# A change to a kernel

A Trainium2 kernel in raw Bass. Each change is traced through the code before it is run; then its result is given, and at the end why.

## The inputs

From the reference program:

~~~python
kernel_name = 'mk_cond_seq_d2_seqx_r2_886ad0'
~~~

The reference program's inputs, by name, type and shape:

~~~text
x: float32 [8, 512, 512]
cond_2048: float32 [8, 1024]
mask_BxS_ik0: int32 [8, 512]
mask_BxSx1_fk1: float32 [8, 512, 1]
L0_cond_norm_scale: float32 [512]
L0_cond_norm_bias: float32 [512]
L0_cond_Wq: float32 [512, 512]
L0_cond_bq: float32 [512]
L0_cond_Wk: float32 [512, 512]
L0_cond_bk: float32 [512]
L0_cond_Wv: float32 [512, 512]
L0_cond_bv: float32 [512]
L0_cond_film_emb_W: float32 [1024, 1024]
L0_cond_film_emb_b: float32 [1024]
L0_cond_film_norm_scale: float32 [512]
L0_cond_film_norm_bias: float32 [512]
L0_cond_film_out_W: float32 [512, 512]
L0_cond_film_out_b: float32 [512]
L1_cond_ln_w: float32 [512]
L1_cond_ln_b: float32 [512]
L1_cond_Wq: float32 [512, 512]
L1_cond_bq: float32 [512]
L1_cond_Wk: float32 [512, 512]
L1_cond_bk: float32 [512]
L1_cond_Wv: float32 [512, 512]
L1_cond_bv: float32 [512]
L1_cond_W_emb: float32 [1024, 1024]
L1_cond_b_emb: float32 [1024]
L1_cond_ln2_w: float32 [512]
L1_cond_ln2_b: float32 [512]
L1_cond_W_out: float32 [512, 512]
L1_cond_b_out: float32 [512]
~~~

## The kernel

This version passes the check below. Parts that the changes do not touch are left out, as marked.

~~~python
from contextlib import ExitStack
import concourse.bass as bass
from concourse import mybir
F32 = mybir.dt.float32
F32R = mybir.dt.float32r
I32 = mybir.dt.int32
ALU = mybir.AluOpType
ACT = mybir.ActivationFunctionType
AX_X = mybir.AxisListType.X
P = 128
BATCHES, SEQ, DIM, EMB = 8, 512, 512, 1024
TILES = SEQ // P
CHUNKS = DIM // P
EMB_CHUNKS = EMB // P
LAYERS = 2
HEADS = (16, 8)
ITERS = LAYERS * BATCHES
EPS = 1e-5
MASKED_0 = -1e30
MASKED_1 = -1e6
Q, K, V, O = range(4)
SPLIT_ORDER = (K, V, Q, O)
FILM_PARTS = 4
RAW_PARTS = ([("weights", 0, m) for m in (K, V, Q)] + [("film", 0, n) for n in range(FILM_PARTS)]
             + [("weights", 0, O)] + [("film", 1, n) for n in range(FILM_PARTS)]
             + [("weights", 1, m) for m in SPLIT_ORDER])
VCOLS = P + 2
BCOLS = P + 4
GROUP = 256
PARAMS = 5 * CHUNKS + 2 * CHUNKS
LN_SCALE, LN_BIAS, BK, FILM_SCALE, FILM_BIAS, FILM_EMB_BIAS = (r * CHUNKS for r in range(6))
def build_program(nc, a, out):
    with ExitStack() as ctx:
        def sb(name, shape, dt=F32):
            return ctx.enter_context(nc.sbuf_tensor(name, shape, dt))
        def sem(name):
            return ctx.enter_context(nc.semaphore(name))
        x_mid = nc.dram_tensor("x_between_layers", [BATCHES, SEQ, DIM], F32).ap()
        def rows(ap, b):
            return ap[b, :, :].rearrange("(p t) d -> p t d", t=TILES) if isinstance(b, int) else \
                ap[bass.ds(b, 1), :, :].rearrange("a (p t) d -> (a p) t d", t=TILES)
        source = (a["x"], x_mid)
        target = (x_mid, out)
        w_high = [sb(f"w_high_{n}", [P, CHUNKS, DIM], F32R) for n in "qkvo"]
        w_low = [sb(f"w_low_{n}", [P, CHUNKS, DIM], F32R) for n in "qkvo"]
        raw = sb("raw_weights", [P, 2 * CHUNKS, DIM])
# ... lines 47 to 68 left out
        xT = sb("xT", [P, 2, SEQ])
        xT_high = sb("xT_high", [P, CHUNKS, SEQ], F32R)
        xT_low = sb("xT_low", [P, CHUNKS, SEQ], F32R)
# ... lines 72 to 89 left out
        gate = sb("gate", [P, 2, SEQ])
        gT_high = sb("gT_high", [P, CHUNKS, SEQ], F32R)
        gT_low = sb("gT_low", [P, CHUNKS, SEQ], F32R)
# ... lines 93 to 96 left out
        psum_t = ctx.enter_context(nc.psum_tensor("psum_t", [P, 2, CHUNKS, P], F32))
        psum_w = ctx.enter_context(nc.psum_tensor("psum_w", [P, 2, DIM], F32))
        psum_k = ctx.enter_context(nc.psum_tensor("psum_k", [P, TILES, DIM], F32))
# ... lines 100 to 104 left out
        def y_psum_of(t):
            at = CHUNKS * (t % 2)
            return quads[:, at:at + CHUNKS, :]
# ... lines 108 to 112 left out
        film_high_ready, film_low_ready, film_used, film_copied, film_turned, film_step = (
            sem("film_high_ready"), sem("film_low_ready"), sem("film_used"), sem("film_copied"),
            sem("film_turned"), sem("film_step"))
# ... lines 116 to 118 left out
        w_high_ready, w_low_ready = sem("w_high_ready"), sem("w_low_ready")
# ... lines 120 to 122 left out
        xT_psum, xT_ready, xT_high_ready, xT_low_ready = (
            sem("xT_psum"), sem("xT_ready"), sem("xT_high_ready"), sem("xT_low_ready"))
        k_psum, k_max_done, k_max_turned, k_top_step, k_shift_ready, k_shift_spread, k_shift_rows_ready, k_shifted, k_exp_ready = (
            sem("k_psum"), sem("k_max_done"), sem("k_max_turned"), sem("k_top_step"),
            sem("k_shift_ready"), sem("k_shift_spread"), sem("k_shift_rows_ready"), sem("k_shifted"), sem("k_exp_ready"))
        v_psum, v_ready, v_masks_ready = sem("v_psum"), sem("v_ready"), sem("v_masks_ready")
        q_psum, q_biased, q_max_done, q_shifted, q_exp_ready = (
            sem("q_psum"), sem("q_biased"), sem("q_max_done"), sem("q_shifted"), sem("q_exp_ready"))
# ... lines 131 to 136 left out
        yT_psum, gate_ready, g_high_ready, g_low_ready = (
            sem("yT_psum"), sem("gate_ready"), sem("g_high_ready"), sem("g_low_ready"))
        o_psum, res_loaded, res_biased, o_added, stored = (
            sem("o_psum"), sem("res_loaded"), sem("res_biased"), sem("o_added"), sem("stored"))
# ... lines 141 to 144 left out
        MASK_STEPS = 6
        HEAD_BLOCK_PIECES = sum(2 + 2 * (h // CHUNKS) for h in HEADS)
        ATT_STEPS = 3 + CHUNKS
        FILM_STEPS = 6
        block = ctx.enter_context(nc.Block())
        def film_slot(layer, part):
            n = RAW_PARTS.index(("film", layer, part))
            return raw[:, n % 2 * CHUNKS:(n % 2 + 1) * CHUNKS, :], raw_loaded[n % 2], 16 * (n // 2 + 1)
        FILM_AT = (O, K)
        def wait_apart(eng, semaphore, value):
            eng.wait_ge(semaphore, value)
            eng.sem_inc(waits_passed, 1)
        def run_iterations(eng, iteration, output_stage):
            for layer in range(LAYERS):
                first, last = layer * BATCHES, layer * BATCHES + BATCHES - 1
                iteration(layer, first, first > 0, True)
                with eng.Fori(first + 1, last) as i:
                    iteration(layer, i, True, True)
                iteration(layer, last, True, last + 1 < ITERS)
            output_stage(LAYERS - 1, ITERS - 1)
        def fixed(i, value):
            return isinstance(i, int) and i == value
        def residual_of(j):
            return x_in if fixed(j, ITERS - 1) else x_res
        LAST_0, FIRST_1 = BATCHES - 1, BATCHES
        @block.sync
        def _(sp):
            def key(layer, name):
                return a[("L0_cond_", "L1_cond_")[layer] + name]
# ... lines 174 to 189 left out
            def load_x(i, layer):
                if layer:
                    sp.wait_ge(stored, 16 * (i - BATCHES + 1))
                sp.dma_start(x_in[:, :, :], rows(source[layer], i - BATCHES * layer)).then_inc(x_loaded, 16)
            def load_bias(layer, m, to, loaded):
                sp.dma_start(to, key(layer, BIAS_NAMES[layer][m]).partition_broadcast(P)).then_inc(loaded, 16)
            def load_params(layer):
                at = 0
                for name in PARAM_NAMES[layer]:
                    n = a[name].shape[0] // P
                    sp.dma_start(param_in[at:at + n, layer, :], a[name].rearrange("(c p) -> c p", p=P))\
                      .then_inc(params_loaded[layer], 16)
                    at += n
# ... lines 203 to 218 left out
            def iteration(layer, i, with_output, with_next):
                if fixed(i, FIRST_1):
                    load_raw(15)
                if with_next:
                    sp.wait_ge(xT_psum, CHUNKS * (i + 1))
                    load_x(i + 1, 1 if fixed(i, LAST_0) else layer)
                else:
                    sp.wait_ge(xT_psum, CHUNKS * ITERS)
                    sp.dma_start(x_in[:, :, :], rows(source[layer], i - BATCHES * layer)).then_inc(last_res_loaded, 16)
                if fixed(i, 0):
                    for n in range(3, 10):
                        load_raw(n)
                if with_output:
                    load_residual(0 if fixed(i, FIRST_1) else layer, i - 1)
                if fixed(i, LAST_0):
                    for n in range(10, 15):
                        load_raw(n)
                    sp.wait_ge(q_biased, TILES * BATCHES)
                    load_bias(1, Q, bias_q[:, :], bias_q_loaded)
                    sp.wait_ge(att_built, BATCHES)
                    load_bias(1, V, bias_v_row, bias_v_loaded)
                if with_output:
                    store(0 if fixed(i, FIRST_1) else layer, i - 1)
                if fixed(i, FIRST_1):
                    sp.wait_ge(res_biased, TILES * BATCHES)
                    load_bias(1, O, bias_o[:, :], bias_o_loaded)
            def load_residual(layer, j):
                sp.dma_start(x_res[:, :, :], rows(source[layer], j - BATCHES * layer)).then_inc(res_loaded, 16)
            def store(layer, j):
                sp.wait_ge(o_added, TILES * (j + 1))
                sp.dma_start(rows(target[layer], j - BATCHES * layer), x_res[:, :, :]).then_inc(stored, 16)
                wait_apart(sp, stored, 16 * (j + 1))
            def output_stage(layer, j):
                for t in range(TILES):
                    sp.wait_ge(o_added, TILES * j + t + 1)
                    sp.dma_start(rows(target[layer], j - BATCHES * layer)[:, t, :], residual_of(j)[:, t, :])\
                      .then_inc(last_stored, 16)
            run_iterations(sp, iteration, output_stage)
            sp.wait_ge(stored, 16 * (ITERS - 1))
            sp.wait_ge(last_stored, 16 * TILES)
        @block.tensor
        def _(pe):
            def split_product(dst, lhs_high, lhs_low, rhs_high, rhs_low, before=None):
                for c in range(CHUNKS):
                    if before is not None:
                        before(c)
                    for n, (lhs, rhs) in enumerate(((lhs_high, rhs_high), (lhs_high, rhs_low), (lhs_low, rhs_high))):
                        last = pe.matmul(dst, lhs(c), rhs[:, c, :], start=(c == 0 and n == 0),
                                         stop=(c == CHUNKS - 1 and n == 2))
                return last
            def project(dst, t, m, before=None):
                return split_product(dst, lambda c: xT_high[:, c, t * P:(t + 1) * P],
                                     lambda c: xT_low[:, c, t * P:(t + 1) * P], w_high[m], w_low[m], before)
            def weights_split(layer, n):
                pe.wait_ge(w_high_ready, CHUNKS * (4 * layer + n + 1))
                pe.wait_ge(w_low_ready, CHUNKS * (4 * layer + n + 1))
            def film_part(layer, part):
                pe.wait_ge(film_low_ready, CHUNKS * (FILM_PARTS * layer + part + 1))
                if part == 0:
                    if layer:
                        pe.wait_ge(gate_ready, CHUNKS * LAST_0)
                    else:
                        pe.wait_ge(xT_ready, CHUNKS)
                    pe.wait_ge(emb_parts_ready, 2)
                if part == 2:
                    pe.wait_ge(film_copied, 2 * layer + 1)
                for c in range(CHUNKS):
                    for weights in (w_high, w_low):
                        first, last = part % 2 == c == 0 and weights is w_high, part % 2 and c == CHUNKS - 1
                        mm = pe.matmul(film_rows_psum, emb_parts[:, part % 2 * CHUNKS + c, :],
                                       weights[FILM_AT[layer]][:, c, :], start=first,
                                       stop=bool(last and weights is w_low))
                mm.then_inc(film_used, 1)
            def turn_film(layer):
                pe.wait_ge(film_copied, 2 * layer + 2)
                for c in range(2 * CHUNKS):
                    mm = pe.transpose(film_psum[:, c, :], film_rows[:, c * P:(c + 1) * P],
                                      ident[0:2 * BATCHES, 0:2 * BATCHES])
                mm.then_inc(film_turned, 1)
            def turn_x(i, c):
                if c == 0:
                    pe.wait_ge(xn_ready, TILES * (i + 1))
                if c >= 2:
                    pe.wait_ge(xT_ready, CHUNKS * i + c - 1)
                elif not fixed(i, 0):
                    pe.wait_ge(qT_ready, TILES * (i - 1) + c + 3)
                for t in range(TILES):
                    mm = pe.transpose(psum_t[:, c % 2, t, :], x_in[:, t, c * P:(c + 1) * P], ident[:, :])
                mm.then_inc(xT_psum, 1)
            def turn_y(j, c):
                if c == 0:
                    pe.wait_ge(yn_ready, TILES * (j + 1))
                if c < 2:
                    pe.wait_ge(xT_ready, CHUNKS * (min(j + 2, ITERS) if isinstance(j, int) else j + 2) - 1 + c)
                else:
                    pe.wait_ge(gate_ready, CHUNKS * j + c - 1)
                for t in range(TILES):
                    mm = pe.transpose(psum_t[:, c % 2, t, :], y[:, t, c * P:(c + 1) * P], ident[:, :])
                mm.then_inc(yT_psum, 1)
            def out_projection(layer, j, t, alone=False):
                def gate_split(c):
                    pe.wait_ge(g_low_ready, CHUNKS * j + c + 1)
                if t == 0:
                    weights_split(layer, 3)
                if t >= 2 or alone:
                    pe.wait_ge(o_added, TILES * j + t - 1)
                else:
                    pe.wait_ge(q_biased, TILES * (j + 1) + t + 3)
                split_product(psum_w[:, t % 2, :], lambda c: gT_high[:, c, t * P:(t + 1) * P],
                              lambda c: gT_low[:, c, t * P:(t + 1) * P], w_high[O], w_low[O],
                              gate_split if t == 0 else None).then_inc(o_psum, 1)
            def output_stage(layer, j):
                for c in range(CHUNKS):
                    turn_y(j, c)
                for t in range(TILES):
                    out_projection(layer, j, t, alone=True)
            def turn_params(layer):
                pe.wait_ge(params_loaded[layer], 16 * len(PARAM_NAMES[layer]))
                pe.transpose(psum_w[:, layer, 0:PARAMS], param_in[:, layer, :], ident[0:PARAMS, 0:PARAMS])\
                  .then_inc(params_turned, 1)
            def turn_condition():
                pe.wait_ge(emb_silu, 1)
                for c in range(EMB_CHUNKS):
                    mm = pe.transpose(psum_w[:, 1, P + c * BATCHES:P + (c + 1) * BATCHES],
                                      emb[:, c * P:(c + 1) * P], ident[0:BATCHES, 0:BATCHES])
                mm.then_inc(emb_turned, 1)
            pe.wait_ge(consts_step, 3)
            turn_params(0)
# ... lines 347 to 350 left out
            def iteration(layer, i, with_output, with_next):
                with_film, layer_film = fixed(i, 0) or fixed(i, LAST_0), int(fixed(i, LAST_0))
                def k_ready(c):
                    if fixed(i, 0):
                        pe.wait_ge(w_low_ready, c + 1)
                    pe.wait_ge(xT_low_ready, CHUNKS * i + c + 1)
                if fixed(i, FIRST_1):
                    weights_split(1, 0)
                for t in range(TILES):
                    if not fixed(i, 0):
                        if t == 0:
                            pe.wait_ge(y_ready, TILES * (i - 1) + 3)
                        if t == 2:
                            pe.wait_ge(y_ready, TILES * i)
                    if with_output and t == 3:
                        turn_y(i - 1, 0)
                        turn_y(i - 1, 1)
                    project(psum_k[:, t, :], t, K, k_ready if t == 0 else None).then_inc(k_psum, 1)
                def v_projection(t):
                    if t >= 2:
                        pe.wait_ge(v_ready, TILES * i + t - 1)
                    elif t == 1 and fixed(i, 0):
                        pe.wait_ge(emb_parts_ready, 2)
                    project(psum_w[:, t % 2, :], t, V).then_inc(v_psum, 1)
                if fixed(i, layer * BATCHES):
                    weights_split(layer, 1)
                if fixed(i, 0):
# ... lines 378 to 390 left out
                for c in range(CHUNKS):
                    mm = pe.transpose(psum_t[:, 0, c, :], k_max[:, c * P:(c + 1) * P], ident[:, :])
                mm.then_inc(k_max_turned, 1)
                v_projection(2)
                pe.wait_ge(k_shift_ready, i + 1)
                pe.matmul(psum_t[:, 0, :, :].rearrange("p c n -> p (c n)"), ones[:, :],
                          k_shift[:, :, :].rearrange("p c n -> p (c n)"), start=True, stop=True)\
                  .then_inc(k_shift_spread, 1)
                v_projection(3)
                if with_film:
                    film_part(layer_film, 0)
                if fixed(i, layer * BATCHES):
                    weights_split(layer, 2)
                for t in range(TILES):
                    if t < 2:
                        pe.wait_ge(v_ready, TILES * i + t + 3)
                    else:
                        pe.wait_ge(q_biased, TILES * i + t - 1)
                    project(psum_w[:, t % 2, :], t, Q).then_inc(q_psum, 1)
                    if with_film and t == 2:
                        film_part(layer_film, 1)
                pe.wait_ge(k_exp_ready, TILES * (i + 1))
                pe.wait_ge(v_ready, TILES * (i + 1))
                pe.wait_ge(v_masks_ready, 2 * (i + 1))
                for g in range(CHUNKS):
                    for t in range(TILES):
                        mm = pe.matmul(att_psum[:, g, 0:VCOLS], k_exp[:, t, g * P:(g + 1) * P], v[:, t, g, :],
                                       start=(t == 0), stop=(t == TILES - 1))
                mm.then_inc(att_done, 1)
                if with_film:
                    film_part(layer_film, 2)
                def turn_att():
                    pe.wait_ge(att_built, i + 1)
                    for g in range(CHUNKS):
                        mm = pe.transpose(att_turned_psum[:, g, :], att_of[layer][:, g, 0:P], ident[:, :])
                    mm.then_inc(att_turned, 1)
# ... lines 427 to 442 left out
                def attend(t):
                    pe.wait_ge(qT_ready, TILES * i + t + 1)
                    if t == 0:
                        pe.wait_ge(att_ready, i + 1)
                    if t >= 2:
                        pe.wait_ge(y_ready, TILES * i + t - 1)
                    for g in range(CHUNKS):
                        mm = pe.matmul(y_psum_of(t)[:, g, 0:BCOLS], qT[:, t, g, :], att_of[layer][:, g, :],
                                       start=True, stop=True)
                    mm.then_inc(y_psum, 1)
# ... lines 453 to 482 left out
                    turn_x(i + 1, 3)
                attend(3)
                if not with_next:
                    for t in range(1, TILES):
                        out_projection(out_layer, i - 1, t)
            run_iterations(pe, iteration, output_stage)
        @block.vector
        def _(dve):
# ... lines 491 to 500 left out
            def next_xn(i):
                dve.wait_ge(x_scale_done, 2 * (i + 1))
                dve.wait_ge(x_moments_done, TILES * (i + 1))
                for t in range(TILES):
                    dve.tensor_scalar(x_in[:, t, :], x_in[:, t, :], x_moments[:, t, 0:1], x_rstd[:, t:t + 1],
                                      ALU.subtract, ALU.mult).then_inc(xn_ready, 1)
            def split_weights(layer, n):
                m = SPLIT_ORDER[n]
                slot = RAW_PARTS.index(("weights", layer, m)) % 2
                for c in range(CHUNKS):
                    dve.wait_ge(w_high_ready, CHUNKS * (4 * layer + n) + c + 1)
                    dve.tensor_tensor(w_low[m][:, c, :], raw[:, slot * CHUNKS + c, :], w_high[m][:, c, :],
                                      ALU.subtract).then_inc(w_low_ready, 1)
            def v_bias_blocks(layer):
                dve.wait_ge(bias_v_loaded, 16 * (layer + 1))
                dve.wait_ge(head_blocks_ready, HEAD_BLOCK_PIECES)
                dve.tensor_tensor(bias_v[:, :, :], bias_v[:, :, :],
                                  head_blocks[layer][:, :].unsqueeze(1).to_broadcast([P, CHUNKS, P]), ALU.mult)\
                   .then_inc(bias_v_ready, 1)
# ... lines 520 to 522 left out
            def copy_params(layer):
                dve.wait_ge(params_turned, layer + 1)
                dve.tensor_copy(params[:, layer, :], psum_w[:, layer, 0:PARAMS]).then_inc(params_ready, 1)
            next_xn(0)
            copy_params(0)
            split_weights(0, 0)
            dve.wait_ge(masks_loaded, 32)
            m0, m1 = slice(0, BATCHES), slice(BATCHES, ITERS)
            dve.memset(sum_mask[:, m1, :], 1.0).then_inc(masks_step, 1)
            dve.tensor_scalar(k_mask[:, m0, :], masked_in[:, :, :], 1.0, MASKED_0,
                              ALU.is_equal, ALU.mult).then_inc(masks_step, 1)
            dve.tensor_scalar(v_mask[:, m0, :], masked_in[:, :, :], 1.0, None, ALU.not_equal).then_inc(masks_step, 1)
            dve.tensor_scalar(sum_mask[:, m0, :], masked_in[:, :, :], 1.0, None, ALU.not_equal).then_inc(masks_step, 1)
            dve.tensor_scalar(k_mask[:, m1, :], v_mask[:, m1, :], -1.0, 1.0, ALU.mult, ALU.add).then_inc(masks_step, 1)
            dve.wait_ge(masks_step, 5)
            dve.tensor_scalar(k_mask[:, m1, :], k_mask[:, m1, :], MASKED_1, None, ALU.mult).then_inc(masks_step, 1)
            dve.wait_ge(masks_step, MASK_STEPS)
            split_weights(0, 1)
            def split_film(layer, part):
                slot = film_slot(layer, part)[0]
                for c in range(CHUNKS):
                    done = CHUNKS * (FILM_PARTS * layer + part) + c + 1
                    dve.wait_ge(film_high_ready, done)
                    dve.tensor_tensor(w_low[FILM_AT[layer]][:, c, :], slot[:, c, :], w_high[FILM_AT[layer]][:, c, :],
                                      ALU.subtract)\
                       .then_inc(film_low_ready, 1)
            def copy_film_rows(layer, half):
                dve.wait_ge(film_used, FILM_PARTS * layer + 2 * half + 2)
                dve.tensor_copy(film_rows[:, half * DIM:(half + 1) * DIM], film_rows_psum).then_inc(film_copied, 1)
            def film(layer):
                at = slice(layer * BATCHES, (layer + 1) * BATCHES)
                scale = film_scale[:, at, :].rearrange("p b c -> p c b")
                shift = film_shift[:, at, :].rearrange("p b c -> p c b")
                def param(r):
                    return params[:, layer, r:r + CHUNKS].unsqueeze(2).to_broadcast([P, CHUNKS, BATCHES])
                steps = FILM_STEPS * layer
                dve.wait_ge(film_turned, layer + 1)
                dve.tensor_reduce(film_sums[:, :, :], film_psum.rearrange("p c (h b) -> p c b h", h=2), AX_X, ALU.add)\
                   .then_inc(film_step, 1)
                dve.wait_ge(film_step, steps + 1)
                dve.tensor_tensor(scale, film_sums[:, 0:CHUNKS, :], param(FILM_EMB_BIAS), ALU.add).then_inc(film_step, 1)
                dve.wait_ge(film_step, steps + 2)
                dve.scalar_tensor_tensor(out=shift, in0=scale, scalar=1.0, in1=param(FILM_BIAS),
                                         op0=ALU.add, op1=ALU.mult).then_inc(film_step, 1)
                dve.wait_ge(film_step, steps + 3)
                dve.scalar_tensor_tensor(out=scale, in0=scale, scalar=1.0, in1=param(FILM_SCALE),
                                         op0=ALU.add, op1=ALU.mult).then_inc(film_step, 1)
                dve.tensor_tensor(shift, shift, film_sums[:, CHUNKS:2 * CHUNKS, :], ALU.add).then_inc(film_step, 1)
                dve.wait_ge(film_step, steps + 5)
                dve.tensor_tensor(shift, shift, param(FILM_EMB_BIAS + CHUNKS), ALU.add).then_inc(film_step, 1)
            def normalise_y(j):
                dve.wait_ge(y_scale_done, 2 * (j + 1))
                dve.wait_ge(y_moments_done, TILES * (j + 1))
                for t in range(TILES):
                    dve.tensor_scalar(y[:, t, :], y[:, t, :], y_moments[:, t, 0:1], y_rstd[:, t:t + 1],
                                      ALU.subtract, ALU.mult).then_inc(yn_ready, 1)
            def split_gate(j, c):
                dve.wait_ge(g_high_ready, CHUNKS * j + c + 1)
                dve.tensor_tensor(gT_low[:, c, :], gate[:, c % 2, :], gT_high[:, c, :], ALU.subtract)\
                   .then_inc(g_low_ready, 1)
            def add_residual(j, t):
                dve.wait_ge(o_psum, TILES * j + t + 1)
                dve.wait_ge(res_biased, TILES * j + t + 1)
                x_sum = residual_of(j)[:, t, :]
                dve.tensor_tensor(x_sum, x_sum, psum_w[:, t % 2, :], ALU.add).then_inc(o_added, 1)
            def output_stage(layer, j):
                for c in range(CHUNKS):
                    split_gate(j, c)
                for t in range(TILES):
                    add_residual(j, t)
            def iteration(layer, i, with_output, with_next):
# ... lines 594 to 598 left out
                if with_output:
                    normalise_y(i - 1)
                for t in range(TILES):
                    dve.wait_ge(k_psum, TILES * i + t + 1)
                    mask = k_mask[:, bass.ds(i, 1), t:t + 1].rearrange("p a t -> p (a t)")
                    if t == 0:
                        dve.tensor_scalar(k_max[:, :], psum_k[:, t, :], mask, None, ALU.add).then_inc(k_max_done, 1)
                    else:
                        dve.wait_ge(k_max_done, TILES * i + t)
# ... lines 608 to 624 left out
                dve.wait_ge(k_top_step, 3 * i + 2)
                dve.tensor_tensor(k_top[:, 2, :], params[:, layer, BK:BK + CHUNKS], k_top[:, 1, :], ALU.subtract).then_inc(k_top_step, 1)
                dve.wait_ge(k_top_step, 3 * i + 3)
                dve.tensor_tensor(k_shift[:, :, :], ident[:, :].unsqueeze(1).to_broadcast([P, CHUNKS, P]),
                                  k_top[:, 2, :].unsqueeze(2).to_broadcast([P, CHUNKS, P]), ALU.mult)\
                   .then_inc(k_shift_ready, 1)
                if with_film:
                    split_film(layer_film, 0)
                dve.wait_ge(k_shift_rows_ready, i + 1)
                for t in range(TILES):
                    dve.tensor_tensor(k_exp[:, t, :], psum_k[:, t, :], k_shift_rows[:, :], ALU.add)\
                       .then_inc(k_shifted, 1)
                if fixed(i, 0):
                    split_weights(0, 2)
                    v_bias_blocks(0)
                    dve.wait_ge(bias_q_loaded, 16)
                if fixed(i, FIRST_1):
                    split_weights(1, 2)
                    v_bias_blocks(1)
                    dve.wait_ge(bias_q_loaded, 32)
                if with_next:
                    next_x(i + 1)
                for t in range(TILES):
                    dve.wait_ge(q_psum, TILES * i + t + 1)
                    dve.tensor_tensor(q[:, t, :], psum_w[:, t % 2, :], bias_q[:, :], ALU.add)\
                       .then_inc(q_biased, 1)
                    dve.wait_ge(q_biased, TILES * i + t + 1)
                    dve.tensor_reduce(q_max[:, t, 0:heads], q[:, t, :].rearrange("p (h e) -> p h e", e=width),
                                      AX_X, ALU.max).then_inc(q_max_done, 1)
# ... lines 654 to 712 left out
                if not with_next:
                    add_residual(i - 1, 1)
                    normalise_y(i)
                    add_residual(i - 1, 2)
                    add_residual(i - 1, 3)
                if fixed(i, 0):
                    split_weights(0, 3)
                if fixed(i, LAST_0):
# ... lines 721 to 725 left out
        def _(act):
            def split_weights(layer, n):
                m = SPLIT_ORDER[n]
                at = RAW_PARTS.index(("weights", layer, m))
                act.wait_ge(raw_loaded[at % 2], 16 * (at // 2 + 1))
                if m == FILM_AT[layer]:
                    act.wait_ge(film_used, FILM_PARTS * (layer + 1))
                if layer:
                    act.wait_ge({K: k_psum, V: v_psum, Q: q_psum, O: o_psum}[m], TILES * BATCHES)
                for c in range(CHUNKS):
                    act.copy(w_high[m][:, c, :], raw[:, at % 2 * CHUNKS + c, :]).then_inc(w_high_ready, 1)
            def split_film(layer, part):
                slot, loaded, count = film_slot(layer, part)
                act.wait_ge(loaded, count)
                before = FILM_PARTS * layer + part
                if before:
                    act.wait_ge(film_used, before)
                for c in range(CHUNKS):
                    act.copy(w_high[FILM_AT[layer]][:, c, :], slot[:, c, :]).then_inc(film_high_ready, 1)
            def scale_x(i, layer):
                for c in range(CHUNKS):
                    act.wait_ge(xT_psum, CHUNKS * i + c + 1)
                    if c >= 2:
                        act.wait_ge(xT_low_ready, CHUNKS * i + c - 1)
                    act.activation(xT[:, c % 2, :], psum_t[:, c % 2, :, :].rearrange("p t s -> p (t s)"),
                                   ACT.Identity, scale=params[:, layer, LN_SCALE + c:LN_SCALE + c + 1],
                                   bias=params[:, layer, LN_BIAS + c:LN_BIAS + c + 1]).then_inc(xT_ready, 1)
                    act.wait_ge(xT_ready, CHUNKS * i + c + 1)
                    act.copy(xT_high[:, c, :], xT[:, c % 2, :]).then_inc(xT_high_ready, 1)
            def preload_silu():
                act.activation(table_scratch[:, 1:2], table_scratch[:, 0:1], ACT.Silu).then_inc(table_loaded, 1)
# ... lines 757 to 765 left out
            def activate(j, c):
                act.wait_ge(yT_psum, CHUNKS * j + c + 1)
                if c >= 2:
                    act.wait_ge(g_low_ready, CHUNKS * j + c - 1)
                cond = bass.ds(j, 1)
                act.activation(gate[:, c % 2, :], psum_t[:, c % 2, :, :].rearrange("p t s -> p (t s)"), ACT.Silu,
                               scale=film_scale[:, cond, c:c + 1].rearrange("p a c -> p (a c)"),
                               bias=film_shift[:, cond, c:c + 1].rearrange("p a c -> p (a c)")).then_inc(gate_ready, 1)
                act.wait_ge(gate_ready, CHUNKS * j + c + 1)
                act.copy(gT_high[:, c, :], gate[:, c % 2, :]).then_inc(g_high_ready, 1)
            def output_stage(layer, j):
                for c in range(CHUNKS):
                    activate(j, c)
            def iteration(layer, i, with_output, with_next):
                if with_output:
                    for c in range(CHUNKS):
                        activate(i - 1, c)
                with_film, layer_film = fixed(i, 0) or fixed(i, LAST_0), int(fixed(i, LAST_0))
                def mask_v(t):
                    act.wait_ge(v_psum, TILES * i + t + 1)
                    act.activation(v[:, t, :, 0:P], psum_w[:, t % 2, :].rearrange("p (g n) -> p g n", g=CHUNKS),
                                   ACT.Copy, scale=v_mask[:, bass.ds(i, 1), t:t + 1].rearrange("p a t -> p (a t)"))\
                       .then_inc(v_ready, 1)
                if fixed(i, 0):
                    act.wait_ge(masks_step, MASK_STEPS)
                mask_v(0)
                if with_film:
                    split_film(layer_film, 0)
                mask_v(1)
                mask_v(2)
                act.wait_ge(k_shift_spread, i + 1)
                act.copy(k_shift_rows[:, :], psum_t[:, 0, :, :].rearrange("p c n -> p (c n)"))\
                   .then_inc(k_shift_rows_ready, 1)
                mask_v(TILES - 1)
                for t in range(TILES):
                    act.wait_ge(k_shifted, TILES * i + t + 1)
                    act.activation(k_exp[:, t, :], k_exp[:, t, :], ACT.Exp,
                                   bias=k_mask[:, bass.ds(i, 1), t:t + 1].rearrange("p a t -> p (a t)"))\
                       .then_inc(k_exp_ready, 1)
                if with_film:
                    split_film(layer_film, 1)
                for t in range(TILES):
                    act.wait_ge(q_shifted, TILES * i + t + 1)
                    act.activation(q[:, t, :], q[:, t, :], ACT.Exp).then_inc(q_exp_ready, 1)
                    if with_film and t == 2:
                        split_film(layer_film, 2)
                if with_film:
                    split_film(layer_film, 3)
                for t in range(TILES):
                    act.wait_ge(qT_psum, TILES * i + t + 1)
                    act.copy(qT[:, t, :, :], psum_t[:, t % 2, :, :]).then_inc(qT_ready, 1)
                    if fixed(i, LAST_0) and t == 1:
                        split_weights(1, 0)
                if with_next:
                    scale_x(i + 1, 1 if fixed(i, LAST_0) else layer)
                act.wait_ge(table_loaded, i + 2)
                preload_silu()
                if fixed(i, 0):
                    split_weights(0, 3)
                if fixed(i, LAST_0):
                    split_weights(1, 1)
                    split_weights(1, 2)
                if fixed(i, FIRST_1):
                    split_weights(1, 3)
            run_iterations(act, iteration, output_stage)
        @block.gpsimd
        def _(pool):
            def scale_of(moments, var, rstd, count, done, i):
                wait_apart(pool, count, TILES * (i + 1))
                pool.tensor_scalar(var[:, :], moments[:, :, 1], EPS, None, ALU.add).then_inc(done, 1)
                pool.wait_ge(done, 2 * i + 1)
                pool.tensor_tensor(rstd[:, :], var[:, :], minus_half[:, :], ALU.pow).then_inc(done, 1)
            def split_x(i):
                for c in range(CHUNKS):
                    pool.wait_ge(xT_high_ready, CHUNKS * i + c + 1)
                    pool.tensor_tensor(xT_low[:, c, :], xT[:, c % 2, :], xT_high[:, c, :], ALU.subtract)\
                        .then_inc(xT_low_ready, 1)
# ... lines 843 to 857 left out
                    pool.memset(piece, value).then_inc(head_blocks_ready, 1)
                    pieces += 1
                    pool.wait_ge(head_blocks_ready, pieces)
            split_x(0)
            pool.wait_ge(masks_step, MASK_STEPS)
            pool.wait_ge(bias_o_loaded, 16)
            def bias_residual(j):
                if fixed(j, ITERS - 1):
                    pool.wait_ge(last_res_loaded, 16)
                else:
                    pool.wait_ge(res_loaded, 16 * (j + 1))
                for t in range(TILES):
                    x_biased = residual_of(j)[:, t, :]
                    pool.tensor_tensor(x_biased, x_biased, bias_o[:, :], ALU.add)\
                        .then_inc(res_biased, 1)
            def output_stage(layer, j):
                bias_residual(j)
            def iteration(layer, i, with_output, with_next):
                width = DIM // HEADS[layer]
                if not (isinstance(i, int) and i == 0):
                    pool.wait_ge(att_done, i)
                for n, table in enumerate((sum_mask, v_mask)):
                    row = table[:, bass.ds(i, 1), :].rearrange("p a t -> p (a t)")
                    pool.tensor_copy(v[:, :, :, P + n], row.unsqueeze(2).to_broadcast([P, TILES, CHUNKS]))\
                        .then_inc(v_masks_ready, 1)
                if with_next:
                    scale_of(x_moments, x_var, x_rstd, x_moments_done, x_scale_done, i + 1)
                if with_output:
                    bias_residual(i - 1)
                for t in range(TILES):
                    pool.wait_ge(q_max_done, TILES * i + t + 1)
                    rows_q = q[:, t, :].rearrange("p (h e) -> p h e", e=width)
                    pool.tensor_tensor(rows_q, rows_q, q_max[:, t, 0:HEADS[layer]].unsqueeze(2)
                                       .to_broadcast([P, HEADS[layer], width]), ALU.subtract).then_inc(q_shifted, 1)
                if with_next:
                    split_x(i + 1)
                scale_of(y_moments, y_var, y_rstd, y_moments_done, y_scale_done, i)
                if fixed(i, FIRST_1):
                    pool.wait_ge(bias_o_loaded, 32)
            run_iterations(pool, iteration, output_stage)
NAMES = ({Q: "Wq", K: "Wk", V: "Wv", O: "film_out_W"}, {Q: "Wq", K: "Wk", V: "Wv", O: "W_out"})
BIAS_NAMES = ({Q: "bq", K: "bk", V: "bv", O: "film_out_b"}, {Q: "bq", K: "bk", V: "bv", O: "b_out"})
PARAM_NAMES = (
# ... lines 901 to 904 left out
def kernel(**inputs):
# ... lines 906 to 910 left out
    for name, value in inputs.items():
        value = np.ascontiguousarray(value)
        arrays[f"in_{name}"] = value
        aps[name] = nc.dram_tensor(f"in_{name}", value.shape, mybir.dt.from_np(value.dtype),
                                   kind="ExternalInput").ap()
    out = nc.dram_tensor("out_x", (BATCHES, SEQ, DIM), F32, kind="ExternalOutput").ap()
# ... lines 917 to 920 left out
~~~

## The check

Each version is built for the chip and then run in the instruction-level simulator with its race detector on. The run must end, and the outputs must be finite and agree with the reference within bounds. A version can fail by a data race, a semaphore race, a deadlock, NaN or inf, wrong values, a read of memory that it has not written, or a refusal by the build. The simulator fills memory that was never written with NaN and refuses most reads of bytes that still belong to an earlier tile. The race detector takes semaphore waits and drains, with what follows from them, as order. Queue order serves between TensorE's matmuls and transposes, except in the row-tile case below; on another engine it does not order a compute instruction's write after an earlier compute instruction's read, whatever the distance. It also counts as data races, when nothing orders them, two engines on one PSUM bank and 32-partition quadrant, reads included; two matmuls from different row tiles of one tiling mode into one bank and quadrant; and two Pool instructions in which different Q7 cores both read or both write the same 16 partitions, the cores being counted from each operand's start partition. A wait on an engine's compute instruction covers its earlier compute instructions. Most reads of SBUF or PSUM bytes last written under another tensor's name are refused, padding included.

## Change 1, to the kernel above

~~~diff
--- before.py
+++ after.py
@@ -258,22 +258,23 @@
             sp.wait_ge(last_stored, 16 * TILES)
         @block.tensor
         def _(pe):
-            def split_product(dst, lhs_high, lhs_low, rhs_high, rhs_low, before=None):
+            def split_products(tiles, high, low, w, done, before=None):
                 for c in range(CHUNKS):
                     if before is not None:
                         before(c)
-                    for n, (lhs, rhs) in enumerate(((lhs_high, rhs_high), (lhs_high, rhs_low), (lhs_low, rhs_high))):
-                        last = pe.matmul(dst, lhs(c), rhs[:, c, :], start=(c == 0 and n == 0),
-                                         stop=(c == CHUNKS - 1 and n == 2))
-                return last
-            def project(dst, t, m, before=None):
-                return split_product(dst, lambda c: xT_high[:, c, t * P:(t + 1) * P],
-                                     lambda c: xT_low[:, c, t * P:(t + 1) * P], w_high[m], w_low[m], before)
+                    for t, bank in tiles:
+                        rows_of_tile = slice(t * P, (t + 1) * P)
+                        for n, (lhs, rhs) in enumerate(((high, w_high), (high, w_low), (low, w_high))):
+                            mm = pe.matmul(bank, lhs[:, c, rows_of_tile], rhs[w][:, c, :],
+                                           start=(c == 0 and n == 0), stop=(c == CHUNKS - 1 and n == 2))
+                        if c == CHUNKS - 1:
+                            mm.then_inc(done, 1)
+            def project(tiles, m, done, before=None):
+                split_products(tiles, xT_high, xT_low, m, done, before)
             def weights_split(layer, n):
                 pe.wait_ge(w_high_ready, CHUNKS * (4 * layer + n + 1))
                 pe.wait_ge(w_low_ready, CHUNKS * (4 * layer + n + 1))
             def film_part(layer, part):
-                pe.wait_ge(film_low_ready, CHUNKS * (FILM_PARTS * layer + part + 1))
                 if part == 0:
                     if layer:
                         pe.wait_ge(gate_ready, CHUNKS * LAST_0)
@@ -283,12 +284,13 @@
                 if part == 2:
                     pe.wait_ge(film_copied, 2 * layer + 1)
                 for c in range(CHUNKS):
+                    pe.wait_ge(film_low_ready, CHUNKS * (FILM_PARTS * layer + part) + c + 1)
                     for weights in (w_high, w_low):
                         first, last = part % 2 == c == 0 and weights is w_high, part % 2 and c == CHUNKS - 1
                         mm = pe.matmul(film_rows_psum, emb_parts[:, part % 2 * CHUNKS + c, :],
                                        weights[FILM_AT[layer]][:, c, :], start=first,
                                        stop=bool(last and weights is w_low))
-                mm.then_inc(film_used, 1)
+                    mm.then_inc(film_used, 1)
             def turn_film(layer):
                 pe.wait_ge(film_copied, 2 * layer + 2)
                 for c in range(2 * CHUNKS):
@@ -315,23 +317,23 @@
                 for t in range(TILES):
                     mm = pe.transpose(psum_t[:, c % 2, t, :], y[:, t, c * P:(c + 1) * P], ident[:, :])
                 mm.then_inc(yT_psum, 1)
-            def out_projection(layer, j, t, alone=False):
+            def out_projection(layer, j, *tiles):
                 def gate_split(c):
                     pe.wait_ge(g_low_ready, CHUNKS * j + c + 1)
-                if t == 0:
+                if 0 in tiles:
                     weights_split(layer, 3)
-                if t >= 2 or alone:
-                    pe.wait_ge(o_added, TILES * j + t - 1)
+                if tiles[-1] >= 2 or fixed(j, ITERS - 1):
+                    pe.wait_ge(o_added, TILES * j + tiles[-1] - 1)
                 else:
-                    pe.wait_ge(q_biased, TILES * (j + 1) + t + 3)
-                split_product(psum_w[:, t % 2, :], lambda c: gT_high[:, c, t * P:(t + 1) * P],
-                              lambda c: gT_low[:, c, t * P:(t + 1) * P], w_high[O], w_low[O],
-                              gate_split if t == 0 else None).then_inc(o_psum, 1)
+                    pe.wait_ge(q_biased, TILES * (j + 1) + tiles[-1] + 3)
+                split_products([(t, psum_w[:, t % 2, :]) for t in tiles], gT_high, gT_low, O, o_psum,
+                               gate_split if 0 in tiles else None)
             def output_stage(layer, j):
-                for c in range(CHUNKS):
-                    turn_y(j, c)
-                for t in range(TILES):
-                    out_projection(layer, j, t, alone=True)
+                turn_y(j, 2)
+                turn_y(j, 3)
+                out_projection(layer, j, 0, 1)
+                out_projection(layer, j, 2)
+                out_projection(layer, j, 3)
             def turn_params(layer):
                 pe.wait_ge(params_loaded[layer], 16 * len(PARAM_NAMES[layer]))
                 pe.transpose(psum_w[:, layer, 0:PARAMS], param_in[:, layer, :], ident[0:PARAMS, 0:PARAMS])\
@@ -356,22 +358,24 @@
                     pe.wait_ge(xT_low_ready, CHUNKS * i + c + 1)
                 if fixed(i, FIRST_1):
                     weights_split(1, 0)
-                for t in range(TILES):
-                    if not fixed(i, 0):
+                if fixed(i, 0):
+                    project([(t, psum_k[:, t, :]) for t in range(TILES)], K, k_psum, k_ready)
+                else:
+                    for t in range(TILES):
                         if t == 0:
                             pe.wait_ge(y_ready, TILES * (i - 1) + 3)
                         if t == 2:
                             pe.wait_ge(y_ready, TILES * i)
-                    if with_output and t == 3:
-                        turn_y(i - 1, 0)
-                        turn_y(i - 1, 1)
-                    project(psum_k[:, t, :], t, K, k_ready if t == 0 else None).then_inc(k_psum, 1)
+                        if with_output and t == 3:
+                            turn_y(i - 1, 0)
+                            turn_y(i - 1, 1)
+                        project([(t, psum_k[:, t, :])], K, k_psum, k_ready if t == 0 else None)
                 def v_projection(t):
                     if t >= 2:
                         pe.wait_ge(v_ready, TILES * i + t - 1)
                     elif t == 1 and fixed(i, 0):
                         pe.wait_ge(emb_parts_ready, 2)
-                    project(psum_w[:, t % 2, :], t, V).then_inc(v_psum, 1)
+                    project([(t, psum_w[:, t % 2, :])], V, v_psum)
                 if fixed(i, layer * BATCHES):
                     weights_split(layer, 1)
                 if fixed(i, 0):
@@ -397,8 +401,6 @@
                           k_shift[:, :, :].rearrange("p c n -> p (c n)"), start=True, stop=True)\
                   .then_inc(k_shift_spread, 1)
                 v_projection(3)
-                if with_film:
-                    film_part(layer_film, 0)
                 if fixed(i, layer * BATCHES):
                     weights_split(layer, 2)
                 for t in range(TILES):
@@ -406,9 +408,9 @@
                         pe.wait_ge(v_ready, TILES * i + t + 3)
                     else:
                         pe.wait_ge(q_biased, TILES * i + t - 1)
-                    project(psum_w[:, t % 2, :], t, Q).then_inc(q_psum, 1)
-                    if with_film and t == 2:
-                        film_part(layer_film, 1)
+                    project([(t, psum_w[:, t % 2, :])], Q, q_psum)
+                    if with_film and t % 2 == 0:
+                        film_part(layer_film, t // 2)
                 pe.wait_ge(k_exp_ready, TILES * (i + 1))
                 pe.wait_ge(v_ready, TILES * (i + 1))
                 pe.wait_ge(v_masks_ready, 2 * (i + 1))
@@ -483,8 +485,11 @@
                     turn_x(i + 1, 3)
                 attend(3)
                 if not with_next:
-                    for t in range(1, TILES):
-                        out_projection(out_layer, i - 1, t)
+                    out_projection(out_layer, i - 1, 1)
+                    out_projection(out_layer, i - 1, 2)
+                    turn_y(i, 0)
+                    turn_y(i, 1)
+                    out_projection(out_layer, i - 1, 3)
             run_iterations(pe, iteration, output_stage)
         @block.vector
         def _(dve):
@@ -504,13 +509,19 @@
                 for t in range(TILES):
                     dve.tensor_scalar(x_in[:, t, :], x_in[:, t, :], x_moments[:, t, 0:1], x_rstd[:, t:t + 1],
                                       ALU.subtract, ALU.mult).then_inc(xn_ready, 1)
-            def split_weights(layer, n):
+            def split_weight(layer, n, c):
                 m = SPLIT_ORDER[n]
                 slot = RAW_PARTS.index(("weights", layer, m)) % 2
+                dve.wait_ge(w_high_ready, CHUNKS * (4 * layer + n) + c + 1)
+                dve.tensor_tensor(w_low[m][:, c, :], raw[:, slot * CHUNKS + c, :], w_high[m][:, c, :],
+                                  ALU.subtract).then_inc(w_low_ready, 1)
+            def split_weights(layer, n):
                 for c in range(CHUNKS):
-                    dve.wait_ge(w_high_ready, CHUNKS * (4 * layer + n) + c + 1)
-                    dve.tensor_tensor(w_low[m][:, c, :], raw[:, slot * CHUNKS + c, :], w_high[m][:, c, :],
-                                      ALU.subtract).then_inc(w_low_ready, 1)
+                    split_weight(layer, n, c)
+            def split_first_x(c):
+                dve.wait_ge(xT_high_ready, c + 1)
+                dve.tensor_tensor(xT_low[:, c, :], xT[:, c % 2, :], xT_high[:, c, :], ALU.subtract)\
+                   .then_inc(xT_low_ready, 1)
             def v_bias_blocks(layer):
                 dve.wait_ge(bias_v_loaded, 16 * (layer + 1))
                 dve.wait_ge(head_blocks_ready, HEAD_BLOCK_PIECES)
@@ -525,7 +536,11 @@
                 dve.tensor_copy(params[:, layer, :], psum_w[:, layer, 0:PARAMS]).then_inc(params_ready, 1)
             next_xn(0)
             copy_params(0)
-            split_weights(0, 0)
+            split_weight(0, 0, 0)
+            for c in range(1, CHUNKS):
+                split_weight(0, 0, c)
+                split_first_x(c - 1)
+            split_first_x(CHUNKS - 1)
             dve.wait_ge(masks_loaded, 32)
             m0, m1 = slice(0, BATCHES), slice(BATCHES, ITERS)
             dve.memset(sum_mask[:, m1, :], 1.0).then_inc(masks_step, 1)
@@ -547,7 +562,7 @@
                                       ALU.subtract)\
                        .then_inc(film_low_ready, 1)
             def copy_film_rows(layer, half):
-                dve.wait_ge(film_used, FILM_PARTS * layer + 2 * half + 2)
+                dve.wait_ge(film_used, CHUNKS * (FILM_PARTS * layer + 2 * half + 2))
                 dve.tensor_copy(film_rows[:, half * DIM:(half + 1) * DIM], film_rows_psum).then_inc(film_copied, 1)
             def film(layer):
                 at = slice(layer * BATCHES, (layer + 1) * BATCHES)
@@ -586,8 +601,8 @@
                 x_sum = residual_of(j)[:, t, :]
                 dve.tensor_tensor(x_sum, x_sum, psum_w[:, t % 2, :], ALU.add).then_inc(o_added, 1)
             def output_stage(layer, j):
-                for c in range(CHUNKS):
-                    split_gate(j, c)
+                split_gate(j, 2)
+                split_gate(j, 3)
                 for t in range(TILES):
                     add_residual(j, t)
             def iteration(layer, i, with_output, with_next):
@@ -599,6 +614,8 @@
                 if with_output:
                     normalise_y(i - 1)
                 for t in range(TILES):
+                    if t == TILES - 1 and fixed(i, layer * BATCHES):
+                        split_weights(layer, 2)
                     dve.wait_ge(k_psum, TILES * i + t + 1)
                     mask = k_mask[:, bass.ds(i, 1), t:t + 1].rearrange("p a t -> p (a t)")
                     if t == 0:
@@ -628,18 +645,16 @@
                 dve.tensor_tensor(k_shift[:, :, :], ident[:, :].unsqueeze(1).to_broadcast([P, CHUNKS, P]),
                                   k_top[:, 2, :].unsqueeze(2).to_broadcast([P, CHUNKS, P]), ALU.mult)\
                    .then_inc(k_shift_ready, 1)
-                if with_film:
-                    split_film(layer_film, 0)
                 dve.wait_ge(k_shift_rows_ready, i + 1)
                 for t in range(TILES):
                     dve.tensor_tensor(k_exp[:, t, :], psum_k[:, t, :], k_shift_rows[:, :], ALU.add)\
                        .then_inc(k_shifted, 1)
+                if with_film:
+                    split_film(layer_film, 0)
                 if fixed(i, 0):
-                    split_weights(0, 2)
                     v_bias_blocks(0)
                     dve.wait_ge(bias_q_loaded, 16)
                 if fixed(i, FIRST_1):
-                    split_weights(1, 2)
                     v_bias_blocks(1)
                     dve.wait_ge(bias_q_loaded, 32)
                 if with_next:
@@ -714,6 +729,8 @@
                     add_residual(i - 1, 1)
                     normalise_y(i)
                     add_residual(i - 1, 2)
+                    split_gate(i, 0)
+                    split_gate(i, 1)
                     add_residual(i - 1, 3)
                 if fixed(i, 0):
                     split_weights(0, 3)
@@ -729,7 +746,7 @@
                 at = RAW_PARTS.index(("weights", layer, m))
                 act.wait_ge(raw_loaded[at % 2], 16 * (at // 2 + 1))
                 if m == FILM_AT[layer]:
-                    act.wait_ge(film_used, FILM_PARTS * (layer + 1))
+                    act.wait_ge(film_used, CHUNKS * FILM_PARTS * (layer + 1))
                 if layer:
                     act.wait_ge({K: k_psum, V: v_psum, Q: q_psum, O: o_psum}[m], TILES * BATCHES)
                 for c in range(CHUNKS):
@@ -737,10 +754,10 @@
             def split_film(layer, part):
                 slot, loaded, count = film_slot(layer, part)
                 act.wait_ge(loaded, count)
-                before = FILM_PARTS * layer + part
-                if before:
-                    act.wait_ge(film_used, before)
+                before = CHUNKS * (FILM_PARTS * layer + part - 1)
                 for c in range(CHUNKS):
+                    if before >= 0:
+                        act.wait_ge(film_used, before + c + 1)
                     act.copy(w_high[FILM_AT[layer]][:, c, :], slot[:, c, :]).then_inc(film_high_ready, 1)
             def scale_x(i, layer):
                 for c in range(CHUNKS):
@@ -858,7 +875,6 @@
                     pool.memset(piece, value).then_inc(head_blocks_ready, 1)
                     pieces += 1
                     pool.wait_ge(head_blocks_ready, pieces)
-            split_x(0)
             pool.wait_ge(masks_step, MASK_STEPS)
             pool.wait_ge(bias_o_loaded, 16)
             def bias_residual(j):
~~~

### Trace

1. Hunks, in the diff's order.
- PE `split_products`/`project`: several row tiles per call, chunk outermost, `then_inc(done, 1)` at c=3. Touches psum_k, psum_w, xT_high/low, gT_high/low.
- `film_part`: per-chunk `film_low_ready` waits, `film_used` incremented per chunk.
- `out_projection(layer, j, *tiles)`; PE `output_stage` turns only y chunks 2, 3, and pairs tiles 0, 1.
- PE iteration: at i=0 four K tiles interleaved in psum_k; film part 0 moves behind Q tile 0.
- PE last iteration: tiles 1, 2 of batch 14, then `turn_y(15, 0)`, `turn_y(15, 1)`, then tile 3 of batch 14.
- DVE: `split_weight`, `split_first_x` (xT_low for batch 0), rescaled `copy_film_rows` wait, `output_stage` splits gates 2, 3 only, Q weight split moves into the K loop, film split 0 moves down, `split_gate(i, 0)`, `split_gate(i, 1)` placed before `add_residual(i - 1, 3)`.
- ACT: `film_used` thresholds rescaled, per chunk in `split_film`.
- Pool: `split_x(0)` removed.

2. Interleaved K at i=0. Does one group's start flag clear another's bits? Tile t writes `psum_k[:, t, :]`, 512 fp32 = 2 KiB, one bank each. Every bank gets start at c=0, n=0, then 11 accumulating matmuls. The four zero regions are different banks. k_psum goes to 1..4 at c=3, in tile order, after each tile's last matmul. `k_ready(c)` precedes all reads of chunk c. Closed by the bank index t. The paired output tiles 0, 1 use psum_w banks 0 and 1, equally separate.

3. The wait for that pair at j=15: `tiles[-1]`=1 and `fixed(15, 15)` give `o_added` >= 60. That covers `add_residual(14, 0..3)`, so both psum_w banks have been read. Tile 2 waits 61, tile 3 waits 62. For single tiles of j=14: tile 1 waits q_biased 64, tile 2 waits o_added 57, tile 3 waits o_added 58. These match the old formula. Bank reuse closes.

4. xT_low_ready now has two incrementing engines. Can pool's increments mix with DVE's? DVE gives 1..4. Pool's first is in `split_x(1)` after xT_high_ready >= 5, from ACT after xT_psum >= 5, from PE's `turn_x(1, 0)`, behind K at i=0, which waited xT_low_ready 4. Ordered. ACT at c=2, 3 of batch 0 waits 1, 2, given by DVE's first two splits, so xT[:, c%2] is not overwritten early. The operands are SBUF fp32 minus fp32r into fp32r, the form DVE uses for weights.

5. Can DVE's interleaving block? `split_first_x(0)` stands behind `split_weight(0, 0, 1)`, while ACT's `scale_x(0)` chunk 2 needs xT_low_ready 1. If ACT copies the K weights first, all closes. The ACT prelude is left out, so nothing is concluded from it.

6. Removed pool `split_x(0)`: does pool lose an order it used? Its next x work, `scale_of` for batch 1, waits x_moments_done 8. DVE gives that after `next_xn(0)`, which itself waited x_scale_done 2. The overwritten x_var and x_rstd are covered.

7. Q weight split earlier. At i=0, t=3, DVE waits w_high_ready 9..12. The printed ACT iteration has no split (0, 2), so those copies belong to its prelude. At i=8 it waits 25..28, which ACT gives at the end of iteration 7. w_low[Q] at i=8 overwrites bytes read by PE's Q of batch 7; ACT waited q_psum >= 32 before its w_high copy, which DVE waits for. Closed. DVE's places for splits (1, 0) and (1, 1) are left out.

8. Film counts. Layer 0 part 0: before=-4, no wait. Part 1: before=0, waits 1..4, which PE gives chunk by chunk on the w_low matmul, the last reader. Part 3: before=8, waits 9..12. Layer 1 part 0: 13..16, already reached. `copy_film_rows(0, 0)` waits 8, half 1 waits 16; layer 1: 24, 32. ACT's O split waits 16, K split waits 32. Each equals four times the old count. PE's part 0 behind Q tile 0 needs film_low_ready 4, from DVE after k_shifted; that needs k_shift_rows_ready, from ACT behind `mask_v(2)`, whose producer PE has already issued. No cycle. The raw-slot waits in `load_raw` are left out.

9. Last iteration, i=15, on PE: out(14, 1), out(14, 2), turn_y(15, 0), turn_y(15, 1), out(14, 3). Is it a deadlock? DVE runs add(14, 1), normalise_y(15), add(14, 2), split_gate(15, 0), split_gate(15, 1), add(14, 3). turn_y(15, 0) needs yn_ready 64, given before the gates. out(14, 3) needs o_added 58, given by add(14, 1). ACT's `activate(15, 0)` needs yT_psum 61, given by turn_y(15, 0). split_gate(15, 0) needs g_high_ready 61. All advance; no cycle. psum_t is also free: attend(3) waited qT_ready 64.

10. But what do those calls touch in the gate buffers? gT_high is `[P, CHUNKS, SEQ]`, a single copy without batch parity. `out_projection(14, 3)` reads `gT_high[:, c, 384:512]` and `gT_low[:, c, 384:512]` for c=0..3, and needs batch 14's gates. ACT, on reaching `output_stage`, runs `activate(15, 0)`: `act.wait_ge(yT_psum, 61)`, writes gate[:, 0, :], `act.wait_ge(gate_ready, 61)`, then `act.copy(gT_high[:, 0, :], gate[:, 0, :])`. That writes all 512 columns, 384..511 included.

11. Does anything hold that copy until out(14, 3) finishes? yT_psum 61 is attached to turn_y(15, 0), issued before out(14, 3), so it covers only earlier PE work. There is no o_psum wait in `activate`; c=0 has no g_low_ready wait either. ACT's earlier `table_loaded` 17 concerns its own scratch. In the other direction, out(14, 3) waits only o_added 58, from DVE's add(14, 1), before the gates. Nothing orders the pair.

12. The same for DVE: `split_gate(15, 0)` waits g_high_ready 61 and writes `gT_low[:, 0, :]`. Its o_psum waits so far reach 59 (tile 2). o_psum 60, the end of out(14, 3), is awaited only afterwards in `add_residual(14, 3)`. Chunk 1 repeats both conflicts. Before the change, all tiles of batch 14 preceded turn_y(15, 0) on PE, so yT_psum 61 covered those reads.

13. Chunks 2 and 3 in the output stage: turn_y(15, 2) is issued after out(14, 3), so yT_psum 63 covers its reads. The fault is limited to chunks 0 and 1.

14. Weighing: the missing order on gT_high (ACT write against PE read), and likewise on gT_low (DVE write), holds on every schedule, since no wait chain joins them. Wrong values in batch 14's last row tile could follow from timing, but the race detector meets the unordered pair first. The unseen ACT prelude leaves a small chance of an earlier stall. The forecast is a data race on the gate buffers in the last iteration.

Verdict before the run: it fails with a data race (chance of passing: 4 in 100).

### Result

The version failed with a data race.

~~~text
RaceCondition: Single-core race (core 0)
WRITE(gT_high) without proper synchronization with prior op READ(gT_high) which is PE instruction #4488, but this WRITE is only synchronized with PE instructions through #4482.
Prior Instruction I-2370 :  PE Matmult out=[dt.float32@psum_w_set+512:[[1024, 128], [1, 512]]] in=[dt.float32r@w_low_o_set:[[2048, 128], [1, 512]], dt.float32r@gT_high_set+384:[[2048, 128], [1, 128]]] start_tensor_calc=False stop_tensor_calc=False tile_size=(128, 128) tile_position=(0, 0) 
Current Instruction I-4379 : ACT TensorCopy wait:S[gate_ready]>=61 out=[dt.float32r@gT_high_set:[[2048, 128], [1, 512]]] in=[dt.float32@gate_set:[[1024, 128], [1, 512]]]  update:S[g_high_ready]++1
~~~

## Trying a fix

Steps 10 to 12 found this. The message's ACT TensorCopy after `gate_ready` >= 61 is `activate(15, 0)`; the PE read at gT_high+384 is `out_projection(14, 3)`. The copy must wait for `o_psum` 60; placed there, the wait keeps the early turns and also orders DVE's gT_low writes.

~~~diff
--- before.py
+++ after.py
@@ -790,4 +790,6 @@
                                bias=film_shift[:, cond, c:c + 1].rearrange("p a c -> p (a c)")).then_inc(gate_ready, 1)
                 act.wait_ge(gate_ready, CHUNKS * j + c + 1)
+                if c == 0 and fixed(j, ITERS - 1):
+                    act.wait_ge(o_psum, TILES * j)
                 act.copy(gT_high[:, c, :], gate[:, c % 2, :]).then_inc(g_high_ready, 1)
             def output_stage(layer, j):
~~~

`o_psum` 60 comes from the last matmul of `out_projection(14, 3)`, so ACT's copies of chunks 0 and 1 follow its reads, and DVE's splits follow through `g_high_ready` 61 and 62. No cycle arises: that projection needs only `o_added` 58, which `add_residual(14, 1)` gives before the gate splits, and the two early turns need nothing from the held copy. What remains is a second fault in the output stage that the first one hid; its printed waits appear closed. Chance of passing: 92 in 100.

The patched version passed the check.

The run confirms the order on `gT_high` and `gT_low` in the simulator; the patched version was not run on a chip. It cures the fault, and both early turns stay. Given up is overlap with `out_projection(14, 3)`: the chunk 0 copy waits, with all that ACT and DVE do behind it. `add_residual(14, 3)` needs that projection in any case, and now also comes after the held copies and splits of chunks 0 and 1. Placing both turns after that projection on PE would also mend it.

## Why change 1 failed

The check's rule decides: a wait on an engine's compute instruction covers that engine's earlier compute instructions, not those issued later. In the passing kernel every projection of batch 14 stood before `turn_y(15, 0)` on PE, so the wait on `yT_psum` covered their reads. The Trainium skill's architecture overview calls unsynchronised access by parallel engines a real hazard; a chip could mix batch 15's gates into batch 14's last tile, depending on timing (not run).

The trace in hindsight. The forecast was right, by the true cause. Steps 10 and 11 decided it, and both hold. The recounts of `o_added` 58, 60, 61 and 62, `q_biased` 64, `film_used` 8, 16, 24 and 32, and `yT_psum` 61 to 63 hold as well.

Step 12's second conflict, DVE's write of `gT_low` with `o_psum` waited only to 59, is not in the message. In the patched version DVE's wait on `g_high_ready` 61 follows ACT's wait for `o_psum` 60, so that write is ordered too.

Step 5 left the ACT prelude open. The patched version keeps the start-up interleaving, so its pass settles that for the simulator. Step 6 attributes `x_moments_done` to DVE, whose lines are left out; steps 7 and 8 mark other left-out parts.

To carry over. When work of the next batch is moved ahead of a last read of this batch on one engine, recheck each semaphore that the moved instruction increments: a wait on it no longer covers the reads now issued after it, so the overwriters that it releases need another wait that does. A buffer with one copy for both batches is where it shows.
